# Decoder layer: causal self-attention, masked cross-attention, layer norms, gated feed-forward

A Trainium2 kernel in raw Bass, and a series of changes to it. Each change is traced through the code, then its result is given.

For each of two sequences the kernel runs rotary causal self-attention, cross-attention over 77 context keys, layer norms and a gated feed-forward block. Self-attention walks 48 `STEPS` of four heads: TensorE writes scores into `S_BANK`, ScalarE exponentiates them into `prob`, Pool zeroes the future keys in the diagonal blocks, and TensorE accumulates the values in `Y_BANK`. The row maxima come from separate max units, 24 for each head pair, and reach the score product as extra rows placed by DMA. The turn, rows and y transposes share `R_BANK` (and at first `Y_BANK`) in the order of the list `ROUNDS`. Every engine has its own instruction stream, and counted semaphores, those in `names` cleared at the barrier after each sequence, order the sharing of buffers and banks between engines.

## The inputs

The reference program's inputs, by name, type and shape:

~~~text
x: float32 [2, 1024, 256]
ctx_1024: float32 [2, 77, 256]
mask_SxS2_bf1: bool [1024, 77]
L0_attn_w_qkv: float32 [256, 768]
L0_attn_w_proj: float32 [256, 256]
L0_xattn_Wq: float32 [256, 256]
L0_xattn_bq: float32 [256]
L0_xattn_Wk: float32 [256, 256]
L0_xattn_bk: float32 [256]
L0_xattn_Wv: float32 [256, 256]
L0_xattn_bv: float32 [256]
L0_xattn_Wo: float32 [256, 256]
L0_xattn_bo: float32 [256]
L0_ffn_w1_w: float32 [1024, 256]
L0_ffn_w1_s: float32 [1024]
L0_ffn_w2_w: float32 [1024, 256]
L0_ffn_w2_s: float32 [1024]
L0_ffn_h1_w: float32 [1024, 1024]
L0_ffn_h1_s: float32 [1024]
L0_ffn_h2_w: float32 [1024, 1024]
L0_ffn_h2_s: float32 [1024]
L0_ffn_w3_w: float32 [256, 1024]
L0_ffn_w3_s: float32 [256]
~~~

## The kernel

This version passes the check below. Parts that the changes do not touch are left out, as marked.

~~~python
from contextlib import ExitStack
import numpy as np
import concourse.bass as bass
from concourse import mybir
F32 = mybir.dt.float32
F32R = mybir.dt.float32r
BF16 = mybir.dt.bfloat16
U8 = mybir.dt.uint8
U32 = mybir.dt.uint32
I32 = mybir.dt.int32
ALU = mybir.AluOpType
ACT = mybir.ActivationFunctionType
AXX = mybir.AxisListType.X
P = 128
BATCH, T, D, H, HID, CTX = 2, 1024, 256, 16, 1024, 77
DH = D // H
NT = T // P
KD = D // P
KH = HID // P
NP = H // 2
NG = H // 4
SLOT = 64
MROW = 3 * DH
VW = DH + 1
VROW = H * VW + 16
CP = CTX + 1
CHUNK = 512
NC = T // CHUNK
SCALE = DH ** -0.5
EPS = 1e-5
NEG = -3.0e38
QKBUF = 5
FW = [KD * HID, KD * HID, KH * HID, KH * HID, KH * D]
FO = [sum(FW[:i]) for i in range(6)]
PIECES = 32
PW = FO[5] // PIECES
LOWBITS = 0xFFF
UNITS = [(hh, qt, half) for qt in range(NT) for half in range(1 + qt // 4) for hh in (1, 0)]
NU = len(UNITS)
STEPS = [(g, c, kb) for g in range(NG) for c in range(NC) for kb in range(4 * c + 4)]
LAST = len(STEPS)
NS = LAST // NG
CHUNKS = [(g, c) for g, c, kb in STEPS if kb == 0]
CHUNK_END = [1 + max(s for s in range(LAST) if STEPS[s][:2] == gc) for gc in CHUNKS]
def on_diagonal(s):
    return STEPS[s][2] >= 4 * STEPS[s][1]
def pair_base(p):
    return NS * (p // 2) - (6 if p % 2 == 0 else 0)
def stage_step(p):
    return pair_base(p) - 13
def turn_step(p, i):
    return pair_base(p) - 12 + i
def max_step(p, u):
    return pair_base(p) - 8 + u // 4
def rows_step(p):
    return pair_base(p) - 2
def y_step(n):
    return CHUNK_END[n] + (1 if n % 2 == 0 else 2)
FIRST_STEP = stage_step(0)
FINAL_STEP = y_step(2 * NG - 1)
SHARED = 6
def check_steps(n):
    first = max_step(NP - 1, NU - 1) + 1
    return first + n * (LAST - first) // PIECES
def norm_step(t):
    return (y_step(2 * NG - 2) if t < NT // 2 else FINAL_STEP - NT // 2) + 1 + t
ROUNDS = []
for _s in range(FIRST_STEP, FINAL_STEP + 1):
# ... lines 69 to 71 left out
    if _s == 0:
        EARLY = len(ROUNDS)
ROUND_AT = {r: n for n, r in enumerate(ROUNDS)}
XSTAGE, XTURN, XMAX, XROWS = 8, 7, 6, 5
XLAST = NC * NG
XROUNDS = []
for _s in range(-XSTAGE, XLAST + 2):
# ... lines 79 to 81 left out
    if _s == 0:
        XEARLY = len(XROUNDS)
XROUND_AT = {r: n for n, r in enumerate(XROUNDS)}
XUNITS = [(0, 3), (3, 3), (6, 2)]
XSHARED = 3 * XMAX
XNORM = NG + 2
FFN_STEP = XNORM + NT // 2 + 3
FFN_BANKS = 6
def norm_bank(k, what, t):
    if k == 0:
        if t < NT // 2:
            return {"yt": 0, "proj": 1, "xt": 0, "q": 1}[what]
        return {"yt": 0, "proj": 2, "xt": 4, "q": 6}[what] + t % 2
    return {"yt": 0, "proj": 1, "xt": 0}[what] + (6 if t >= NT // 2 else 0)
def norm_stages(k, s):
    first = [XNORM + t if k else norm_step(t) for t in range(NT)]
    lags = {"yt": 0, "proj": 1, "xt": 3} | ({} if k else {"q": 4})
    return [(what, t) for what, lag in lags.items() for t in range(NT) if first[t] + lag == s]
def bank_before(k, what, t):
    uses = [u for s in range(norm_step(NT - 1) + 5) for u in norm_stages(k, s)]
    uses = [u for u in uses[:uses.index((what, t))] if norm_bank(k, *u) == norm_bank(k, what, t)]
    return uses[-1] if uses else None
def decoder_layer(nc, a):
    with ExitStack() as ctx:
        def sb(name, shape, dt):
            return ctx.enter_context(nc.sbuf_tensor(name, shape, dt))
# ... lines 108 to 114 left out
        bias_v = sb("bias_v", [P, D], F32)
        bias_o = sb("bias_o", [P, D], F32)
        scale_w3 = sb("scale_w3", [P, D], F32)
        scales = sb("scales", [P, 4, KH], F32)
        cos_t = sb("cos_t", [P, NT, DH], F32)
        sin_t = sb("sin_t", [P, NT, DH], F32)
        ident = sb("ident", [P, P], F32)
        ident_bf = sb("ident_bf", [P, P], BF16)
        causal_bf = sb("causal_bf", [P, P], BF16)
        ones = sb("ones", [P, 1], F32)
        minus_half = sb("minus_half", [P, 1], F32)
        xmask_bias = sb("xmask_bias", [P, NT, CP], BF16)
        xmask_t = sb("xmask_t", [P, T], BF16)
        kx_t = sb("kx_t", [P, NP, 2 * CP], F32R)
        vx = sb("vx", [P, VROW], F32)
        tok = sb("tok", [P, NT, D], F32)
        low_bits = sb("low_bits", [P, PW], U32)
        low_max = sb("low_max", [P, 1], F32)
        low_any = sb("low_any", [1, 1], I32)
        max_raw = sb("max_raw", [P, 2, 2, 2, NT], F32)
        max_split = sb("max_split", [P, 2, 2, 2, NT], F32R)
        max_rows = sb("max_rows", [32, 2, P], F32R)
        recip = sb("recip", [P, 16], F32)
        stats = sb("stats", [P, 2, 6], F32)
        mean_var = sb("mean_var", [P, 2, 2], F32)
# ... lines 140 to 142 left out
        def at(name, shape, dt, offset):
            return nc.alloc_sbuf_tensor_at(name, shape, dt, offset=arena + offset)
        O_V, O_QK, O_STAGE, O_T = 0, 9216, 25600, 33792
        O_P = O_T + QKBUF * 8192
        O_Y = O_P + 16384
# ... lines 148 to 174 left out
        bank = [ctx.enter_context(nc.psum_tensor(f"bank{i}", [P, CHUNK], F32)) for i in range(8)]
        def sem(name):
            return ctx.enter_context(nc.semaphore(name))
        w_in, mask_in, ffn_scratch_in, ffn_in = sem("w_in"), sem("mask_in"), sem("ffn_scratch_in"), sem("ffn_in")
        qkv_in = sem("qkv_in")
        set_pool, set_dve = sem("set_pool"), sem("set_dve")
        names = """next_in x_in filled qk_mm v_mm rope_mul rope_add v_evac
            ctx_mm ctx_add ctx_stage ctx_lo ctx_turn ctx_evac
            stage_hi stage_lo round_mm turn_evac rows_evac rows_in0 rows_in1 y_norm
            max_mm max_red max_op score_mm exp_done select_done av_done y_evac
            check_op flag_mm flag_set
            yt_mm yt_evac proj_mm ln_add ln_stats ln_aggr ln_eps ln_rstd ln_done xt_mm xt_evac
            q_mm q_add bo_add x_lo
            xstage_hi xstage_lo xround_mm xturn_evac xrows_evac xrows_in0 xrows_in1 xy_norm
            xmax_mm xmax_red xmax_op xscore_mm xexp_done xmask_dve xmask_pool xav_done xy_evac
            ffn_mm ffn_act ffn_gate act_hi act_lo ffn_out out_done""".split()
        S = {n: sem(n) for n in names}
        first, last = S[names[0]].num, S[names[-1]].num
        assert last - first == len(names) - 1
        def load_sequence(sp, b, arrived):
            sp.dma_start(x_t[:], a["x_t"][bass.ds(b, 1)].rearrange("o (k p) t -> p (o k) t", p=P)).then_inc(arrived, 16)
            sp.dma_start(ctx_t[:], a["ctx_t"][bass.ds(b, 1)].rearrange("o (k p) t -> p (o k) t", p=P)).then_inc(arrived, 16)
            for i, n in enumerate(("w_k", "w_v")):
                sp.dma_start(w_kv[:, i], a[n].rearrange("(k p) n -> p k n", p=P)).then_inc(arrived, 16)
        with nc.Block() as block:
            @block.sync
            def _(sp):
                sp.dma_start(xmask_u8[:], a["mask"].rearrange("(t p) k -> p t k", p=P)).then_inc(mask_in, 16)
                sp.dma_start(xmask_t_u8[:], a["mask_t"]).then_inc(mask_in, 16)
                load_sequence(sp, 0, qkv_in)
                sp.dma_start(w_qkv[:], a["w_qkv"].rearrange("(k p) n -> p k n", p=P)).then_inc(qkv_in, 16)
                sp.dma_start(cos_t[:], a["cos"]).then_inc(qkv_in, 16)
                sp.dma_start(sin_t[:], a["sin"]).then_inc(qkv_in, 16)
            @block.gpsimd
            def _(pool):
                pool.memset(ident[:], 0.0).then_inc(set_pool, 1)
                pool.memset(ident_bf[:], 0.0).then_inc(set_pool, 1)
                pool.memset(causal_bf[:], 0.0).then_inc(set_pool, 1)
                pool.memset(ones[:], 1.0).then_inc(set_pool, 1)
                pool.memset(minus_half[:], -0.5).then_inc(set_pool, 1)
                pool.memset(kx_t[:].bitcast(F32), 0.0).then_inc(set_pool, 1)
                pool.memset(vx[:], 1.0).then_inc(set_pool, 1)
                pool.wait_ge(set_pool, 7)
                for m in (ident, ident_bf):
                    pool.affine_select(out=m[:], in_=m[:], compare_op=ALU.not_equal, fill=1.0, base=0,
                                       pattern=[[-1, P]], channel_multiplier=1).then_inc(set_pool, 1)
                pool.affine_select(out=causal_bf[:], in_=causal_bf[:], compare_op=ALU.is_ge, fill=NEG, base=0,
                                   pattern=[[-1, P]], channel_multiplier=1).then_inc(set_pool, 1)
            @block.vector
            def _(dve):
                dve.memset(xmask_bias[:], 0.0).then_inc(set_dve, 1)
                dve.wait_ge(mask_in, 32)
                dve.wait_ge(set_dve, 1)
                dve.tensor_scalar(xmask_bias[:, :, 0:CTX], xmask_u8[:], 1.0, -NEG, ALU.subtract,
                                  ALU.mult).then_inc(set_dve, 1)
                dve.tensor_copy(xmask_t[0:CTX], xmask_t_u8[:]).then_inc(set_dve, 1)
        with nc.Fori(0, BATCH) as b:
            with nc.Block() as block:
                build_sequence(nc, block, b, dict(locals()), S)
            nc.all_engine_barrier(sems_to_clear=range(first, last + 1))
def build_sequence(nc, block, b, L, S):
    a = L["a"]
    bank, ident, tok, turned, stage, prob = (L[k] for k in ("bank", "ident", "tok", "turned", "stage", "prob"))
    x_t, qk_tok, x_tok, v_sb, y_sb, kx_t, vx = (L[k] for k in ("x_t", "qk_tok", "x_tok", "v_sb", "y_sb", "kx_t", "vx"))
    w_kv, ctx_t, kx_tok = L["w_kv"], L["ctx_t"], L["kx_tok"]
    max_raw, max_split, max_rows, recip = L["max_raw"], L["max_split"], L["max_rows"], L["recip"]
    y_t, x1_t, resid, resid_f, qx_t = L["y_t"], L["x1_t"], L["resid"], L["resid_f"], L["qx_t"]
    x_hl, hid, act_raw, silu_sb, ffn_w, scales = (L[k] for k in ("x_hl", "hid", "act_raw", "silu_sb", "ffn_w", "scales"))
# ... lines 243 to 245 left out
    A_BANK, S_BANK, Y_BANK, R_BANK = bank[0:2], bank[2:6], bank[6], bank[7]
    def round_bank(n, early):
        return Y_BANK if n < early and n % 2 else R_BANK
    def qkt(p, which):
        return turned[p % QKBUF][which]
    def unit_bank(n):
        return bank[n % SHARED] if n < 2 * NU else A_BANK[n % 2]
    def x_unit_bank(n):
        return bank[n % SHARED] if n < XSHARED else A_BANK[n % 2]
    def v_window(v, h):
        return v[:, VW * h:VW * h + 32]
    def consumer(rounds, n, prefix):
        kind = rounds[n][0]
        count = sum(r[0] == kind for r in rounds[:n + 1])
        name = {"turn": "turn_evac", "rows": "rows_evac", "y": "y_norm"}[kind]
        return S[prefix + name], count * (2 if kind == "y" else 1)
    def w_view(i, dtype):
        n = D if i == 4 else HID
        v = ffn_w[:, FO[i]:FO[i + 1]]
        return (v if dtype is F32 else v.bitcast(dtype)).rearrange("p (k n) -> p k n", n=n)
    @block.sync
    def _(sp):
# ... lines 268 to 278 left out
        for p in range(NP):
            if p == 6:
                sp.wait_ge(S["score_mm"], 4 * NS * 2)
                sp.dma_start(x_tok[:], a["x"][bass.ds(b, 1)].rearrange("o (t p) n -> p (o t) n", p=P)).then_inc(S["x_in"], 16)
            sp.wait_ge(S["rows_evac"], p + 1)
            sp.wait_ge(S["turn_evac"], 4 * p + 4)
            sp.wait_ge(S["max_mm"], NU * (p + 1))
            for hh in range(2):
                for r in range(2):
# ... lines 288 to 290 left out
        for p in range(NP):
            sp.wait_ge(S["xrows_evac"], p + 1)
            sp.wait_ge(S["xturn_evac"], 2 * p + 2)
            sp.wait_ge(S["xmax_mm"], 3 * (p + 1))
            for hh in range(2):
                for r in range(2):
                    q0 = 16 * hh + 8 * r
                    row = SLOT * hh + MROW + r
                    sp.dma_start(qx_t[p][row:row + 1, :].bitcast(F32), max_rows[q0:q0 + 8, p % 2, :].bitcast(F32)).then_inc(S[f"xrows_in{p % 2}"], 16)
        with sp.If(b < BATCH - 1):
            sp.wait_ge(S["ffn_mm"], 36 * NC - 4)
            L["load_sequence"](sp, nc.s_assert_within(b + 1, 1, BATCH - 1, skip_runtime_bounds_check_because="the branch is taken below the last sequence alone"), S["next_in"])
            sp.wait_ge(S["next_in"], 16 * 4)
# ... lines 304 to 309 left out
    def _(pe):
# ... lines 311 to 323 left out
        def project_ctx():
            for i in range(2):
                for k in range(KD):
                    m = mm(bank[i][0:CTX, 0:D], ctx_t[:, k], w_kv[:, i, k], start=k == 0, stop=k == KD - 1)
                m.then_inc(S["ctx_mm"], 1)
        def turn_ctx(j):
            if j == 0:
                pe.wait_ge(S["ctx_stage"], 3)
            for q in range(4):
                m = pe.transpose(bank[j][:, P * q:P * q + CTX], ctx_pair(4 * j + q), ident[0:CTX, 0:CTX])
            m.then_inc(S["ctx_turn"], 1)
        def ctx_pair(p):
            return stage[1][0:CTX, 2 * p:2 * p + 2].rearrange("p h a e -> p (h a e)").bitcast(F32)
        def use_round(rounds, at, key, prefix):
            n, early = at[key], XEARLY if prefix else EARLY
            if n >= 1 and n >= early:
                pe.wait_ge(*consumer(rounds, n - 1, prefix))
            if 2 <= n <= early:
                pe.wait_ge(*consumer(rounds, n - 2, prefix))
            return round_bank(n, early)
        def values_bank_free(rounds, early, prefix):
            pe.wait_ge(*consumer(rounds, early - 1, prefix))
            pe.wait_ge(*consumer(rounds, early - 2, prefix))
# ... lines 347 to 356 left out
        def max_unit(p, u):
            n = NU * p + u
            if u == 0:
                pe.wait_ge(S["turn_evac"], 4 * (p + 1))
            ahead = SHARED if p < 2 else 2
            if n >= ahead:
                pe.wait_ge(S["max_red"], n - ahead + 1)
            hh, qt, half = UNITS[u]
            k0, k1 = CHUNK * half, min(CHUNK * (half + 1), P * (qt + 1))
            out, r = unit_bank(n), slice(SLOT * hh, SLOT * (hh + 1))
            diagonal = k1 == P * (qt + 1)
            m = mm(out[:, 0:k1 - k0], qkt(p, 0)[r, P * qt:P * (qt + 1)], qkt(p, 1)[r, k0:k1], start=True, stop=not diagonal)
            if diagonal:
                m = mm(out[:, k1 - k0 - P:k1 - k0], L["ident_bf"][:], L["causal_bf"][:], start=False, stop=True)
            m.then_inc(S["max_mm"], 1)
        def rows(p):
            pe.wait_ge(S["max_op"], 3 * (p + 1))
            out = use_round(ROUNDS, ROUND_AT, ("rows", p, 0), "")
            src = max_split[:, p % 2].rearrange("p h r t -> p (h r t)").bitcast(F32)
            pe.transpose(out[0:32, 0:P], src, ident[:]).then_inc(S["round_mm"], 1)
        def y_turn(n):
            pe.wait_ge(S["y_evac"], n + 1)
            use_round(ROUNDS, ROUND_AT, ("y", n, 0), "")
            for i in range(4):
                m = pe.transpose(R_BANK[:, P * i:P * (i + 1)], y_sb[:, P * i:P * (i + 1)], ident[:])
            m.then_inc(S["round_mm"], 1)
        def score(s, j):
            g, c, kb = STEPS[s]
            if s % NS == 0 and j == 0:
                pe.wait_ge(S["rows_in0"], 64 * (g + 1))
                pe.wait_ge(S["rows_in1"], 64 * (g + 1))
            q0 = max(0, kb - 4 * c) * P
            if s:
                pe.wait_ge(S["exp_done"], 4 * (s - 1) + j + 1)
            elif j == 0:
                pe.wait_ge(S["max_red"], 2 * NU)
            p, r = 2 * g + j // 2, slice(SLOT * (j % 2), SLOT * (j % 2 + 1))
            mm(S_BANK[j][:, 0:CHUNK - q0], qkt(p, 1)[r, P * kb:P * (kb + 1)],
               qkt(p, 0)[r, CHUNK * c + q0:CHUNK * (c + 1)], start=True, stop=True).then_inc(S["score_mm"], 1)
        def values(s):
            g, c, kb = STEPS[s]
            pe.wait_ge(S["exp_done"], 4 * s + 4)
            diag = max(0, kb - 4 * c) if kb >= 4 * c else 0
            if on_diagonal(s):
                pe.wait_ge(S["select_done"], 4 * sum(on_diagonal(i) for i in range(s + 1)))
            n = CHUNKS.index((g, c))
            if s == 0:
# ... lines 404 to 419 left out
        def y_to_features(k, t):
            if t == 0:
                pe.wait_ge(S["xy_norm" if k else "y_norm"], 8 if k else 14)
                pe.wait_ge(S["xmax_red" if k else "max_red"], (3 if k else NU) * NP)
            if t == NT // 2:
                pe.wait_ge(S["xy_norm" if k else "y_norm"], 16)
                pe.wait_ge(S["xy_evac" if k else "exp_done"], XLAST if k else 4 * LAST)
            out = norm_out(k, "yt", t)
            for i in range(KD):
                m = pe.transpose(out[:, P * i:P * (i + 1)], tok[:, t, P * i:P * (i + 1)], ident[:])
            m.then_inc(S["yt_mm"], 1)
        def project_out(k, t):
            pe.wait_ge(S["yt_evac"], NT * k + t + 1)
            out = norm_out(k, "proj", t)
            for i in range(KD):
                m = mm(out[:, 0:D], y_t[t % 2][:, i], L["w_o" if k else "w_proj"][:, i], start=i == 0, stop=i == KD - 1)
            m.then_inc(S["proj_mm"], 1)
        def x_to_features(k, t):
            pe.wait_ge(S["ln_done"], NT * k + t + 1)
            out = norm_out(k, "xt", t)
            for i in range(KD):
                m = pe.transpose(out[:, P * i:P * (i + 1)], tok[:, t, P * i:P * (i + 1)], ident[:])
            m.then_inc(S["xt_mm"], 1)
        def project_q(t):
            pe.wait_ge(S["xt_evac"], t + 1)
            out = norm_out(0, "q", t)
            if t == NT // 2:
                pe.wait_ge(S["y_evac"], 2 * NG)
            for i in range(KD):
                m = mm(out[:, 0:D], x1_t[t % 2][:, i], L["w_q"][:, i], start=i == 0, stop=i == KD - 1)
            m.then_inc(S["q_mm"], 1)
# ... lines 451 to 470 left out
        def x_max(p, u):
# ... lines 472 to 475 left out
            if n >= ahead:
                pe.wait_ge(S["xmax_red"], n - ahead + 1)
            t0, nt = XUNITS[u]
            out = x_unit_bank(n)[:, 0:2 * CP * nt]
            mask = L["xmask_bias"][:, t0:t0 + nt].unsqueeze(2).to_broadcast([P, nt, 2, CP])
            mm(out.rearrange("p (t h k) -> p t h k", h=2, k=CP), L["ident_bf"][:], mask, start=True, stop=False)
            for i in range(nt):
                t = t0 + i
                m = mm(out[:, 2 * CP * i:2 * CP * (i + 1)], qx_t[p][:, P * t:P * (t + 1)], kx_t[:, p], start=False, stop=i == nt - 1)
            m.then_inc(S["xmax_mm"], 1)
        def x_rows(p):
            pe.wait_ge(S["xmax_op"], 2 * (p + 1))
            out = use_round(XROUNDS, XROUND_AT, ("rows", p, 0), "x")
            src = max_split[:, p % 2].rearrange("p h r t -> p (h r t)").bitcast(F32)
            pe.transpose(out[0:32, 0:P], src, ident[:]).then_inc(S["xround_mm"], 1)
        def x_scores(s):
            c, g = divmod(s, NG)
            if c == 0:
                pe.wait_ge(S["xrows_in0"], 64 * (g + 1))
                pe.wait_ge(S["xrows_in1"], 64 * (g + 1))
            if s == 0:
                pe.wait_ge(S["xmax_red"], XSHARED)
            for j in range(4):
                if s:
                    pe.wait_ge(S["xexp_done"], 4 * (s - 1) + j + 1)
                p, hh = 2 * g + j // 2, j % 2
                r = slice(SLOT * hh, SLOT * (hh + 1))
                mm(S_BANK[j][0:CTX, :], kx_t[r, p, CP * hh:CP * hh + CTX],
                   qx_t[p][r, CHUNK * c:CHUNK * (c + 1)], start=True, stop=True).then_inc(S["xscore_mm"], 1)
        def x_values(s):
            g = s % NG
            if s == 0:
                values_bank_free(XROUNDS, XEARLY, "x")
            pe.wait_ge(S["xmask_dve"], 2 * s + 2)
            pe.wait_ge(S["xmask_pool"], 2 * s + 2)
            if s:
                pe.wait_ge(S["xy_evac"], s)
            for j in range(4):
                m = mm(Y_BANK[32 * j:32 * (j + 1), :], v_window(vx[0:CTX], 4 * g + j),
                       prob[4 * (s % 2) + j][0:CTX, :], start=True, stop=True)
            m.then_inc(S["xav_done"], 1)
        def x_y_turn(n):
            pe.wait_ge(S["xy_evac"], n + 1)
            use_round(XROUNDS, XROUND_AT, ("y", n, 0), "x")
            for i in range(4):
                m = pe.transpose(R_BANK[:, P * i:P * (i + 1)], y_sb[:, P * i:P * (i + 1)], ident[:])
            m.then_inc(S["xround_mm"], 1)
# ... lines 523 to 537 left out
            def view(ap):
                return ap if exact else ap.bitcast(F32)
# ... lines 540 to 581 left out
        pe.wait_ge(set_pool, 10)
        pe.wait_ge(set_dve, 3)
        pe.wait_ge(qkv_in, 16 * 7)
        for t in range(NT):
            project_qkv(t)
            if t == 1:
                project_ctx()
            if t == 5:
                turn_ctx(0)
            if t == 6:
                turn_ctx(1)
        pe.wait_ge(S["v_evac"], NT)
        pe.wait_ge(S["rope_mul"], 3 * NT)
        pe.wait_ge(S["ctx_evac"], 4)
        pe.wait_ge(w_in, 16 * 9)
        for s in range(FIRST_STEP, norm_step(NT - 1) + 5):
            units = [(p, u) for p in range(NP) for u in range(NU) if max_step(p, u) == s]
            for j in range(4):
                if 0 <= s < LAST:
                    score(s, j)
                for unit in units[j:j + 1]:
                    max_unit(*unit)
                for kind, i, k in ROUNDS:
                    if kind == "turn" and j == 1 and turn_step(i, k) == s:
                        turn(i, k)
                    if kind == "rows" and j == 1 and rows_step(i) == s:
                        rows(i)
                    if kind == "y" and j == 3 and y_step(i) == s:
                        y_turn(i)
            norm_products(0, s, ("yt", "proj"))
            if 0 <= s - 1 < LAST:
                values(s - 1)
            norm_products(0, s, ("xt", "q"))
        with pe.If(b == 0):
            pe.wait_ge(S["check_op"], PIECES + 3)
            pe.wait_ge(S["q_add"], NT)
            mm(Y_BANK[0:1, 0:1], low_max[:], L["ones"][:], start=True, stop=True).then_inc(S["flag_mm"], 1)
            pe.wait_ge(S["flag_set"], 1)
        pe.wait_ge(S["q_add"], NT)
# ... lines 621 to 645 left out
    def _(act):
        def evac_round(rounds, at, key, prefix, out, name, rows=P, columns=CHUNK):
            act.wait_ge(S[prefix + "round_mm"], at[key] + 1)
            src = round_bank(at[key], XEARLY if prefix else EARLY)[0:rows, 0:columns]
            act.activation(out, src, ACT.Copy).then_inc(S[prefix + name], 1)
        def v_evac(t):
            act.wait_ge(S["v_mm"], t + 1)
            if t == 0:
                act.wait_ge(S["filled"], 3)
            act.activation(v_sb[:, t, 0:H * VW].rearrange("p (h w) -> p h w", w=VW)[:, :, 0:DH],
                           bank[4 + t % 2][:, 0:D].rearrange("p (h e) -> p h e", e=DH), ACT.Copy).then_inc(S["v_evac"], 1)
        def ctx_evac(j):
            act.wait_ge(S["ctx_turn"], j + 1)
            for hh in range(2):
                r = slice(SLOT * hh, SLOT * (hh + 1))
                act.activation(kx_t[r, 4 * j:4 * j + 4, CP * hh:CP * hh + CTX],
                               bank[j][r].rearrange("p (q k) -> p q k", k=P)[:, :, 0:CTX], ACT.Copy).then_inc(S["ctx_evac"], 1)
        def turn_evac(p, i):
            if p >= QKBUF:
                act.wait_ge(S["score_mm"], 4 * NS * ((p - QKBUF) // 2 + 1))
            c = CHUNK * (i % 2)
            evac_round(ROUNDS, ROUND_AT, ("turn", p, i), "", qkt(p, i // 2)[:, c:c + CHUNK], "turn_evac")
        def rows_evac(p):
            if p >= 2:
                act.wait_ge(S[f"rows_in{p % 2}"], 64 * (p // 2))
            evac_round(ROUNDS, ROUND_AT, ("rows", p, 0), "", max_rows[:, p % 2], "rows_evac", 32, P)
        def exps(s, heads):
# ... lines 673 to 676 left out
            for j in heads:
                act.wait_ge(S["score_mm"], 4 * s + j + 1)
                act.activation(prob[4 * (s % 2) + j][:, 0:n], S_BANK[j][:, 0:n], ACT.Exp, scale=SCALE).then_inc(S["exp_done"], 1)
        def yt_evac(k, t):
            n = NT * k + t
# ... lines 682 to 684 left out
            else:
                act.wait_ge(S["score_mm"], 4 * NS * (NG - 1))
            act.activation(y_t[t % 2][:], bank[norm_bank(k, "yt", t)][:, 0:D].rearrange("p (k n) -> p k n", k=KD), ACT.Copy).then_inc(S["yt_evac"], 1)
        def xt_evac(k, t):
            act.wait_ge(S["xt_mm"], NT * k + t + 1)
            if k == 0 and t >= 2:
                act.wait_ge(S["q_mm"], t - 1)
            out = x_hl[0][:, :, P * t:P * (t + 1)] if k else x1_t[t % 2][:]
            act.activation(out, bank[norm_bank(k, "xt", t)][:, 0:D].rearrange("p (k n) -> p k n", k=KD), ACT.Copy).then_inc(S["xt_evac"], 1)
        def norm_evacs(k, s):
            for what, t in norm_stages(k, s):
                if what == "yt":
                    yt_evac(k, t)
                if what == "xt":
                    xt_evac(k, t)
        def x_exps(s):
            if s >= 2:
                act.wait_ge(S["xav_done"], s - 1)
            for j in range(4):
                act.wait_ge(S["xscore_mm"], 4 * s + j + 1)
                act.activation(prob[4 * (s % 2) + j][0:CTX], S_BANK[j][0:CTX, :], ACT.Exp, scale=SCALE).then_inc(S["xexp_done"], 1)
        act.wait_ge(set_pool, 10)
        for t in range(NT):
# ... lines 708 to 761 left out
    def _(dve):
# ... lines 763 to 774 left out
        def ctx_add():
# ... lines 776 to 787 left out
            dve.wait_ge(S["ctx_stage"], 2)
            tt(st[:, :, 1], k, st[:, :, 0].bitcast(F32), ALU.subtract).then_inc(S["ctx_stage"], 1)
        def stage_hi(p):
            if p == 0:
# ... lines 792 to 800 left out
            for i in range(2) if p == 0 else ():
                dve.wait_ge(S["stage_hi"], i + 1)
                src = qk_tok[:, i, p].rearrange("p t (h e) -> p (t h) e", h=2)
                tt(stage[i][:, :, 1 if i else 2], src, stage[i][:, :, 0].bitcast(F32), ALU.subtract).then_inc(S["stage_lo"], 1)
        def reduce_unit(p, u):
            n = NU * p + u
# ... lines 807 to 810 left out
            k = min(CHUNK, P * (qt + 1) - CHUNK * half)
            dve.tensor_reduce(max_raw[:, p % 2, hh, half, qt:qt + 1], unit_bank(n)[:, 0:k], AXX, ALU.max).then_inc(S["max_red"], 1)
        def split_max(p):
            raw, sp = max_raw[:, p % 2], max_split[:, p % 2]
            dve.wait_ge(S["max_red"], NU * (p + 1))
            tt(raw[:, :, 0, 4:NT], raw[:, :, 0, 4:NT], raw[:, :, 1, 4:NT], ALU.max).then_inc(S["max_op"], 1)
            dve.wait_ge(S["max_op"], 3 * p + 1)
            if p >= 2:
                dve.wait_ge(S["round_mm"], ROUND_AT[("rows", p - 2, 0)] + 1)
            dve.tensor_scalar(sp[:, :, 0], raw[:, :, 0], -1.0, None, ALU.mult).then_inc(S["max_op"], 1)
            dve.wait_ge(S["max_op"], 3 * p + 2)
            dve.scalar_tensor_tensor(out=sp[:, :, 1], in0=raw[:, :, 0], scalar=-1.0, in1=sp[:, :, 0].bitcast(F32),
                                     op0=ALU.mult, op1=ALU.subtract).then_inc(S["max_op"], 1)
        def y_evac(n, x=""):
            if n:
                at, rounds = (XROUND_AT, "xround_mm") if x else (ROUND_AT, "round_mm")
                dve.wait_ge(S[rounds], at[("y", n - 1, 0)] + 1)
            dve.wait_ge(S[x + "av_done"], n + 1 if x else CHUNK_END[n])
            dve.tensor_copy(y_sb[:], Y_BANK[:]).then_inc(S[x + "y_evac"], 1)
        def y_norm(n, x=""):
# ... lines 831 to 839 left out
            out = tok[:, 4 * c:4 * c + 4, 4 * DH * g:4 * DH * (g + 1)].rearrange("p i (j e) -> p i j e", e=DH)
            tt(out, y[:, :, :, 0:DH], rc.to_broadcast([P, 4, 4, DH]), ALU.mult).then_inc(S[x + "y_norm"], 1)
        def check_piece(n):
            with dve.If(b == 0):
              if n == 0:
                dve.wait_ge(ffn_in, 16 * 5)
              dve.wait_ge(S["check_op"], n + 1)
              tt(low_bits[:], low_bits[:], ffn_w[:, PW * n:PW * (n + 1)].bitcast(U32), ALU.bitwise_or).then_inc(S["check_op"], 1)
        def ln_stats(n, xr):
            dve.wait_ge(S["ln_add"], n + 1)
            dve.bn_stats(stats[:, n % 2], xr).then_inc(S["ln_stats"], 1)
            dve.wait_ge(S["ln_stats"], n + 1)
            dve.bn_aggr(mean_var[:, n % 2], stats[:, n % 2]).then_inc(S["ln_aggr"], 1)
        def ln_finish(n, xr):
            dve.wait_ge(S["ln_rstd"], n + 1)
            dve.wait_ge(S["ln_aggr"], n + 1)
            dve.tensor_scalar(tok[:, n % NT], xr, mean_var[:, n % 2, 0:1], rstd[:, n % 2], ALU.subtract, ALU.mult).then_inc(S["ln_done"], 1)
        def residual(k, t):
            n = NT * k + t
# ... lines 859 to 861 left out
            dve.wait_ge(S["bo_add"] if k else S["x_in"], t + 1 if k else 16)
            tt(resid[t % 2][:], bank[norm_bank(k, "proj", t)][:, 0:D], x_tok[:, t], ALU.add).then_inc(S["ln_add"], 1)
            ln_stats(n, resid[t % 2][:])
        def q_add(t):
            dve.wait_ge(S["q_mm"], t + 1)
            tt(qk_tok[:, 0, :, t], bank[norm_bank(0, "q", t)][:, 0:D].rearrange("p (a e) -> p a e", a=NP),
               L["bias_q"][:].rearrange("p (a e) -> p a e", a=NP), ALU.add).then_inc(S["q_add"], 1)
        def x_stage_hi(p):
            if p:
                dve.wait_ge(S["xround_mm"], XROUND_AT[("turn", p - 1, 1)] + 1)
            else:
                dve.wait_ge(S["q_add"], NT)
            src = qk_tok[:, 0, p].rearrange("p t (h e) -> p (t h) e", h=2).unsqueeze(2).to_broadcast([P, 2 * NT, 2, DH])
            dve.tensor_copy(stage[0][:, :, 0:2], src).then_inc(S["xstage_hi"], 1)
        def x_reduce(p, u):
            n = 3 * p + u
            if u == 0:
                if p >= 2:
                    dve.wait_ge(S["xmax_op"], 2 * (p - 1))
            dve.wait_ge(S["xmax_mm"], n + 1)
            t0, nt = XUNITS[u]
            src = x_unit_bank(n)[:, 0:2 * CP * nt].rearrange("p (t h k) -> p t h k", h=2, k=CP)[:, :, :, 0:CTX]
            dst = max_raw[:, p % 2, :, 0, t0:t0 + nt].rearrange("p h t -> p t h")
            dve.tensor_reduce(dst, src, AXX, ALU.max).then_inc(S["xmax_red"], 1)
        def x_split_max(p):
            raw, sp = max_raw[:, p % 2], max_split[:, p % 2]
            dve.wait_ge(S["xmax_red"], 3 * (p + 1))
            if p >= 2:
                dve.wait_ge(S["xround_mm"], XROUND_AT[("rows", p - 2, 0)] + 1)
            dve.tensor_scalar(sp[:, :, 0], raw[:, :, 0], -1.0, None, ALU.mult).then_inc(S["xmax_op"], 1)
            dve.wait_ge(S["xmax_op"], 2 * p + 1)
            dve.scalar_tensor_tensor(out=sp[:, :, 1], in0=raw[:, :, 0], scalar=-1.0, in1=sp[:, :, 0].bitcast(F32),
                                     op0=ALU.mult, op1=ALU.subtract).then_inc(S["xmax_op"], 1)
        def x_mask(s):
            for j in range(2):
                dve.wait_ge(S["xexp_done"], 4 * s + j + 1)
                pr = prob[4 * (s % 2) + j][0:CTX]
                tt(pr, pr, L["xmask_t"][0:CTX, CHUNK * (s // NG):CHUNK * (s // NG + 1)], ALU.mult).then_inc(S["xmask_dve"], 1)
        def input_lo(t):
            dve.wait_ge(S["xt_evac"], NT + t + 1)
            sl = slice(P * t, P * (t + 1))
            tt(x_hl[1][:, :, sl], bank[norm_bank(1, "xt", t)][:, 0:D].rearrange("p (k n) -> p k n", k=KD),
               x_hl[0][:, :, sl].bitcast(F32), ALU.subtract).then_inc(S["x_lo"], 1)
        def norm_work(k, s):
            for what, t in norm_stages(k, s):
                if what == "proj":
                    residual(k, t)
            for what, t in norm_stages(k, s - 1):
                if what == "proj":
                    ln_finish(NT * k + t, resid[t % 2][:])
# ... lines 912 to 916 left out
        def hi_part(r, dst):
            dve.tensor_copy(dst, act_raw[r % 3][:]).then_inc(S["act_hi"], 1)
# ... lines 919 to 944 left out
        with dve.If(b == 0):
            dve.wait_ge(S["check_op"], PIECES + 1)
            dve.tensor_scalar(low_bits[:], low_bits[:], LOWBITS, None, ALU.bitwise_and).then_inc(S["check_op"], 1)
            dve.wait_ge(S["check_op"], PIECES + 2)
            dve.tensor_reduce(low_max[:], low_bits[:], AXX, ALU.max).then_inc(S["check_op"], 1)
            dve.wait_ge(S["flag_mm"], 1)
            dve.tensor_copy(low_any[:], Y_BANK[0:1, 0:1]).then_inc(S["flag_set"], 1)
        for s in range(-XSTAGE, FFN_STEP):
            if 0 <= s + XSTAGE < NP:
                x_stage_hi(s + XSTAGE)
            if 0 <= s + XMAX < NP:
                for u in range(3):
                    x_reduce(s + XMAX, u)
                x_split_max(s + XMAX)
            if 0 <= s < XLAST:
                x_mask(s)
            if 0 <= s - 1 < XLAST:
                y_evac(s - 1, "x")
            if 0 <= s - 2 < XLAST:
                y_norm(s - 2, "x")
            norm_work(1, s)
        for c in range(NC):
            for m in range(KH):
                r, n = 24 * c + m, 36 * c + 2 * m + 1
                dve.wait_ge(S["ffn_mm"], n + 1)
                dve.wait_ge(S["ffn_act"], 24 * c + m + 1)
                if r >= 3:
                    dve.wait_ge(S["act_hi"], r - 2)
                    dve.wait_ge(S["act_lo"], r - 2)
                dve.scalar_tensor_tensor(out=act_raw[r % 3][:], in0=bank[n % FFN_BANKS][:], scalar=scales[:, 1, m:m + 1],
                                         in1=silu_sb[:], op0=ALU.mult, op1=ALU.mult).then_inc(S["ffn_gate"], 1)
                dve.wait_ge(S["ffn_gate"], 8 * c + m + 1)
                hi_part(r, hid[0][0][:, m])
# ... lines 978 to 984 left out
            for i in range(5):
                if i < 4:
# ... lines 987 to 990 left out
                    if t >= 2:
                        dve.wait_ge(S["ln_done"], n - 1)
                    tt(xr[:], bank[(36 * c + 32 + i) % FFN_BANKS][:, 0:D], L["scale_w3"][:], ALU.mult).then_inc(S["ffn_out"], 1)
                    dve.wait_ge(S["ffn_out"], t + 1)
                    tt(xr[:], xr[:], tok[:, t], ALU.add).then_inc(S["ln_add"], 1)
                    ln_stats(n, xr[:])
                if i >= 1:
# ... lines 998 to 1000 left out
    def _(pool):
        pt = pool.tensor_tensor
        pool.memset(v_sb[:], 1.0).then_inc(S["filled"], 1)
        pool.memset(stage[0][:, :, 3].bitcast(F32), 0.0).then_inc(S["filled"], 1)
        pool.memset(stage[1][:, :, 3].bitcast(F32), 1.0).then_inc(S["filled"], 1)
        pool.memset(low_bits[:], 0).then_inc(S["check_op"], 1)
        def rope_add(t):
            pool.wait_ge(S["rope_mul"], 3 * (t + 1))
            out = qk_tok[:, :, :, t].rearrange("p a b e -> p (a b) e")
            ra, rb = (r[t % 2][:].rearrange("p (a e) -> p a e", a=2 * NP) for r in (L["rope_a"], L["rope_b"]))
            pt(out, ra, rb, ALU.add).then_inc(S["rope_add"], 1)
        def stage_lo(p):
            for i in range(2):
                pool.wait_ge(S["stage_hi"], 2 * p + i + 1)
                src = qk_tok[:, i, p].rearrange("p t (h e) -> p (t h) e", h=2)
                pt(stage[i][:, :, 1 if i else 2], src, stage[i][:, :, 0].bitcast(F32), ALU.subtract).then_inc(S["stage_lo"], 1)
        def select(s):
            if not on_diagonal(s):
                return
            for j in range(4):
                pool.wait_ge(S["exp_done"], 4 * s + j + 1)
                pr = prob[4 * (s % 2) + j][:, 0:P]
                pool.affine_select(out=pr, in_=pr, compare_op=ALU.is_ge, fill=0.0, base=0,
                                   pattern=[[1, P]], channel_multiplier=-1).then_inc(S["select_done"], 1)
        def ln_rstd(n):
            pool.wait_ge(S["ln_aggr"], n + 1)
            if n >= 2:
                pool.wait_ge(S["ln_done"], n - 1)
            pool.tensor_scalar(var_eps[:, n % 2], mean_var[:, n % 2, 1:2], EPS, None, ALU.add).then_inc(S["ln_eps"], 1)
            pool.wait_ge(S["ln_eps"], n + 1)
            pt(rstd[:, n % 2], var_eps[:, n % 2], L["minus_half"][:], ALU.pow).then_inc(S["ln_rstd"], 1)
        for t in range(NT):
            rope_add(t)
        pool.wait_ge(w_in, 16 * 9)
        for s in range(FIRST_STEP, norm_step(NT - 1) + 5):
            for p in range(1, NP):
# ... lines 1037 to 1041 left out
                if norm_step(t) + 1 == s:
                    ln_rstd(t)
            for t in range(NT):
                if norm_step(t) + 2 == s:
                    pool.wait_ge(S["ln_done"], t + 1)
                    pt(x_tok[:, t], tok[:, t], L["bias_o"][:], ALU.add).then_inc(S["bo_add"], 1)
        for s in range(-XSTAGE, FFN_STEP):
            if 0 <= s + XSTAGE < NP:
                p = s + XSTAGE
                pool.wait_ge(S["xstage_hi"], p + 1)
                src = qk_tok[:, 0, p].rearrange("p t (h e) -> p (t h) e", h=2)
                pt(stage[0][:, :, 2], src, stage[0][:, :, 0].bitcast(F32), ALU.subtract).then_inc(S["xstage_lo"], 1)
            if 0 <= s < XLAST:
                for j in range(2, 4):
                    pool.wait_ge(S["xexp_done"], 4 * s + j + 1)
                    pr = prob[4 * (s % 2) + j][0:CTX]
                    pt(pr, pr, L["xmask_t"][0:CTX, CHUNK * (s // NG):CHUNK * (s // NG + 1)], ALU.mult).then_inc(S["xmask_pool"], 1)
            if 0 <= s - XNORM - 1 < NT:
                ln_rstd(NT + s - XNORM - 1)
        for c in range(NC):
            for r in range(24):
                n = 24 * c + r
                dst = hid[0 if r < 8 or r >= 16 else 1]
                pool.wait_ge(S["act_hi"], n + 1)
                pt(dst[1][:, r % 8], act_raw[n % 3][:], dst[0][:, r % 8].bitcast(F32), ALU.subtract).then_inc(S["act_lo"], 1)
                if c == 0 and FFN_STEP + r - XNORM - 1 < NT:
                    ln_rstd(NT + FFN_STEP + r - XNORM - 1)
            for i in range(4):
                ln_rstd(2 * NT + 4 * c + i)
def rope_tables():
    half = DH // 2
    theta = (np.float32(1.0) / np.float32(10000.0) ** (np.arange(half, dtype=np.float32) / np.float32(half))).astype(np.float32)
    freqs = (np.arange(T, dtype=np.float32)[:, None] * theta[None, :]).astype(np.float32)
    cos = np.repeat(np.cos(freqs), 2, axis=-1).astype(np.float32)
    sin = np.repeat(np.sin(freqs), 2, axis=-1).astype(np.float32)
    sin[:, :half] *= -1
    return [np.ascontiguousarray(t.reshape(NT, P, DH).transpose(1, 0, 2)) for t in (cos, sin)]
def kernel(**inputs):
# ... lines 1080 to 1097 left out
    for name, arr in arrays.items():
        arr = np.ascontiguousarray(arr)
        feeds["in_" + name] = arr
        aps[name] = nc.dram_tensor("in_" + name, arr.shape, mybir.dt.from_np(arr.dtype), kind="ExternalInput").ap()
    for name in ("w1", "w2", "h1", "h2", "w3"):
        aps["scratch_" + name] = nc.dram_tensor("scratch_" + name, arrays[name].shape, F32).ap()
    aps["out"] = nc.dram_tensor("out_0", (BATCH, T, D), F32, kind="ExternalOutput").ap()
# ... lines 1105 to 1108 left out
~~~

## The check

Each version is built for the chip and then run in the instruction-level simulator with its race detector on. The run must end, and the outputs must be finite and agree with the reference within bounds. A version can fail by a data race (a PSUM bank conflict among them), a semaphore race, a deadlock, NaN or inf, wrong values, a read of memory that it has not written, or a refusal by the build. The simulator fills memory that was never written with NaN and refuses most reads of bytes that still belong to an earlier tile.

## Change 1, to the kernel above

~~~diff
--- before.py
+++ after.py
@@ -124,7 +124,7 @@
         ones = sb("ones", [P, 1], F32)
         minus_half = sb("minus_half", [P, 1], F32)
         xmask_bias = sb("xmask_bias", [P, NT, CP], BF16)
-        xmask_t = sb("xmask_t", [P, T], BF16)
+        xmask_bias_t = sb("xmask_bias_t", [P, T], BF16)
         kx_t = sb("kx_t", [P, NP, 2 * CP], F32R)
         vx = sb("vx", [P, VROW], F32)
         tok = sb("tok", [P, NT, D], F32)
@@ -186,7 +186,7 @@
             yt_mm yt_evac proj_mm ln_add ln_stats ln_aggr ln_eps ln_rstd ln_done xt_mm xt_evac
             q_mm q_add bo_add x_lo
             xstage_hi xstage_lo xround_mm xturn_evac xrows_evac xrows_in0 xrows_in1 xy_norm
-            xmax_mm xmax_red xmax_op xscore_mm xexp_done xmask_dve xmask_pool xav_done xy_evac
+            xmax_mm xmax_red xmax_op xscore_mm xexp_done xav_done xy_evac
             ffn_mm ffn_act ffn_gate act_hi act_lo ffn_out out_done""".split()
         S = {n: sem(n) for n in names}
         first, last = S[names[0]].num, S[names[-1]].num
@@ -227,7 +227,7 @@
                 dve.wait_ge(set_dve, 1)
                 dve.tensor_scalar(xmask_bias[:, :, 0:CTX], xmask_u8[:], 1.0, -NEG, ALU.subtract,
                                   ALU.mult).then_inc(set_dve, 1)
-                dve.tensor_copy(xmask_t[0:CTX], xmask_t_u8[:]).then_inc(set_dve, 1)
+                dve.tensor_scalar(xmask_bias_t[0:CTX], xmask_t_u8[:], 1.0, -NEG, ALU.subtract, ALU.mult).then_inc(set_dve, 1)
         with nc.Fori(0, BATCH) as b:
             with nc.Block() as block:
                 build_sequence(nc, block, b, dict(locals()), S)
@@ -500,14 +500,14 @@
                     pe.wait_ge(S["xexp_done"], 4 * (s - 1) + j + 1)
                 p, hh = 2 * g + j // 2, j % 2
                 r = slice(SLOT * hh, SLOT * (hh + 1))
-                mm(S_BANK[j][0:CTX, :], kx_t[r, p, CP * hh:CP * hh + CTX],
-                   qx_t[p][r, CHUNK * c:CHUNK * (c + 1)], start=True, stop=True).then_inc(S["xscore_mm"], 1)
+                q = slice(CHUNK * c, CHUNK * (c + 1))
+                mm(S_BANK[j][0:CTX, :], L["ident_bf"][0:CTX, 0:CTX], L["xmask_bias_t"][0:CTX, q], start=True, stop=False)
+                mm(S_BANK[j][0:CTX, :], kx_t[r, p, CP * hh:CP * hh + CTX], qx_t[p][r, q], start=False, stop=True).then_inc(S["xscore_mm"], 1)
         def x_values(s):
             g = s % NG
             if s == 0:
                 values_bank_free(XROUNDS, XEARLY, "x")
-            pe.wait_ge(S["xmask_dve"], 2 * s + 2)
-            pe.wait_ge(S["xmask_pool"], 2 * s + 2)
+            pe.wait_ge(S["xexp_done"], 4 * s + 4)
             if s:
                 pe.wait_ge(S["xy_evac"], s)
             for j in range(4):
@@ -892,11 +892,6 @@
             dve.wait_ge(S["xmax_op"], 2 * p + 1)
             dve.scalar_tensor_tensor(out=sp[:, :, 1], in0=raw[:, :, 0], scalar=-1.0, in1=sp[:, :, 0].bitcast(F32),
                                      op0=ALU.mult, op1=ALU.subtract).then_inc(S["xmax_op"], 1)
-        def x_mask(s):
-            for j in range(2):
-                dve.wait_ge(S["xexp_done"], 4 * s + j + 1)
-                pr = prob[4 * (s % 2) + j][0:CTX]
-                tt(pr, pr, L["xmask_t"][0:CTX, CHUNK * (s // NG):CHUNK * (s // NG + 1)], ALU.mult).then_inc(S["xmask_dve"], 1)
         def input_lo(t):
             dve.wait_ge(S["xt_evac"], NT + t + 1)
             sl = slice(P * t, P * (t + 1))
@@ -956,8 +951,6 @@
                 for u in range(3):
                     x_reduce(s + XMAX, u)
                 x_split_max(s + XMAX)
-            if 0 <= s < XLAST:
-                x_mask(s)
             if 0 <= s - 1 < XLAST:
                 y_evac(s - 1, "x")
             if 0 <= s - 2 < XLAST:
@@ -1051,11 +1044,6 @@
                 pool.wait_ge(S["xstage_hi"], p + 1)
                 src = qk_tok[:, 0, p].rearrange("p t (h e) -> p (t h) e", h=2)
                 pt(stage[0][:, :, 2], src, stage[0][:, :, 0].bitcast(F32), ALU.subtract).then_inc(S["xstage_lo"], 1)
-            if 0 <= s < XLAST:
-                for j in range(2, 4):
-                    pool.wait_ge(S["xexp_done"], 4 * s + j + 1)
-                    pr = prob[4 * (s % 2) + j][0:CTX]
-                    pt(pr, pr, L["xmask_t"][0:CTX, CHUNK * (s // NG):CHUNK * (s // NG + 1)], ALU.mult).then_inc(S["xmask_pool"], 1)
             if 0 <= s - XNORM - 1 < NT:
                 ln_rstd(NT + s - XNORM - 1)
         for c in range(NC):
~~~

The change masks the cross-attention scores by accumulating `xmask_bias_t` into `S_BANK` through an identity matmul, and drops the multiplies by `xmask_t` and their semaphores. Two things are to be checked: whether the `start=False` score matmul adds onto the bias over all of `S_BANK[j][0:CTX, :]`, and whether `xexp_done` at `4 * s + 4` covers every write to the `prob` tiles `x_values` reads.

`xmask_bias_t` holds (mask - 1) * 3e38: 0 for a kept key, -3e38 for a masked one. Its write is the third `set_dve` increment, and TensorE waits for 3, with `set_pool` at 10 for `ident_bf`. The bias matmul writes `S_BANK[j][0:CTX, :]`, 77 partitions by 512 fp32 columns, one 2 KiB bank. By the Trainium skill's "PSUM — Partial Sum Buffer" page, `start=True` clears the written bits and sets them for these columns, and a following matmul without it adds where they are set. The score matmul names the same output, so all of it is added. Both stand behind the `xexp_done` wait, or at `s == 0` behind `xmax_red` at 18. A masked score scales to about -7.5e37, whose exponential is 0.

`x_exps` raises `xexp_done` four times a step, reaching `4 * s + 4` after all four exponentials of step s. The diff deletes both multiplies, so the exponential is the tile's last write of the step. The next write, in `x_exps(s + 2)`, waits for `xav_done` at s + 1, raised by the last matmul of `x_values(s)`.

Verdict: it passes the check.

Result: the version passed the check.

## Change 2, on top of change 1

~~~diff
--- before.py
+++ after.py
@@ -37,7 +37,7 @@
 LOWBITS = 0xFFF
 UNITS = [(hh, qt, half) for qt in range(NT) for half in range(1 + qt // 4) for hh in (1, 0)]
 NU = len(UNITS)
-STEPS = [(g, c, kb) for g in range(NG) for c in range(NC) for kb in range(4 * c + 4)]
+STEPS = [(g, c, kb) for g in range(NG) for c in ((1, 0) if g < NG - 1 else (0, 1)) for kb in range(4 * c + 4)]
 LAST = len(STEPS)
 NS = LAST // NG
 CHUNKS = [(g, c) for g, c, kb in STEPS if kb == 0]
@@ -892,6 +892,11 @@
             dve.wait_ge(S["xmax_op"], 2 * p + 1)
             dve.scalar_tensor_tensor(out=sp[:, :, 1], in0=raw[:, :, 0], scalar=-1.0, in1=sp[:, :, 0].bitcast(F32),
                                      op0=ALU.mult, op1=ALU.subtract).then_inc(S["xmax_op"], 1)
+        def x_mask(s):
+            for j in range(2):
+                dve.wait_ge(S["xexp_done"], 4 * s + j + 1)
+                pr = prob[4 * (s % 2) + j][0:CTX]
+                tt(pr, pr, L["xmask_t"][0:CTX, CHUNK * (s // NG):CHUNK * (s // NG + 1)], ALU.mult).then_inc(S["xmask_dve"], 1)
         def input_lo(t):
             dve.wait_ge(S["xt_evac"], NT + t + 1)
             sl = slice(P * t, P * (t + 1))
~~~

The change walks chunk 1 before chunk 0 in every group of `STEPS` but the last, and adds a definition of `x_mask` on the vector engine. Two things are to be checked: whether every buffer and semaphore that executed code looks up in `L` and `S` exists, and whether `y_norm` at 14 still covers all of chunk 0 when `y_to_features` starts.

`x_mask` looks up `L["xmask_t"]` and `S["xmask_dve"]`; the version it starts from holds `xmask_bias_t` and a `names` string without `xmask_dve`. Python resolves such lookups when the body is called. The vector loop of that version calls `x_stage_hi`, `x_reduce`, `x_split_max`, `y_evac`, `y_norm` and `norm_work`, so the body emits nothing. `x_values` there waits on `xexp_done`, which `x_exps` raises.

`CHUNKS` becomes (0,1), (0,0), (1,1), (1,0), (2,1), (2,0), (3,0), (3,1), with ends 8, 12, 20, 24, 32, 36, 40, 48. `consumer` counts two `y_norm` increments a round, so 14 means rounds 0 to 6. These include chunk 0 of all four groups, every column of `tok` for t < 4; `t == NT // 2` waits for 16, all eight rounds.

`y_step` moves only for n = 0, 2, 4, from 5, 17, 29 to 9, 21, 33. Steps 9 and 21 also hold a turn, issued at `j == 1` before `y_turn` at `j == 3`. Groups still span 12 steps, so the `score_mm` counts hold, and `values` derives its `select_done` count from `STEPS` itself.

Verdict: it passes the check.

Result: the version passed the check.

## Change 3, to the kernel above

~~~diff
--- before.py
+++ after.py
@@ -506,8 +506,7 @@
             g = s % NG
             if s == 0:
                 values_bank_free(XROUNDS, XEARLY, "x")
-            pe.wait_ge(S["xmask_dve"], 2 * s + 2)
-            pe.wait_ge(S["xmask_pool"], 2 * s + 2)
+            pe.wait_ge(S["xexp_done"], 4 * s + 4)
             if s:
                 pe.wait_ge(S["xy_evac"], s)
             for j in range(4):
~~~

The change makes `x_values` wait on `xexp_done` in place of `xmask_dve` and `xmask_pool`, leaving the mask multiplies where they are. Two things are to be checked: whether the `prob` tiles hold their final values, with no write pending, when `x_values` reads them, and whether the `xav_done` wait in `x_exps` orders its rewrite of `prob` after every earlier access to that tile.

At s = 0 the new wait is met at `xexp_done` 4, after the four exponentials. The same increments release the multiplies: VectorE takes `prob[0]` and `prob[1]` at 1 and 2, and Pool takes `prob[2]` and `prob[3]` at 3 and 4. Pool reports completion in `xmask_pool`, which `x_values` has stopped waiting on; its last `xstage_lo` is raised at s = -1, before the multiplies. The Trainium skill's "Trainium Architecture — The Big Picture" page says engines synchronize only through semaphores. The matmul for j = 2 therefore reads `prob[2][0:CTX, :]` unordered against Pool's `pt(pr, pr, ...)` writing it.

`x_exps(2)` rewrites `prob[0]` to `prob[3]` after `xav_done` reaches 1. That count follows `x_values(0)` but not Pool's multiplies, so Pool's step 0 write is also unordered against the step 2 exponential. This second fault comes later, since `xav_done` needs the racing matmuls first. VectorE's two tiles lose their count too, but `x_mask(0)` precedes `x_reduce(7, u)` in its loop, whose `xmax_red` `x_max` consumes. Pool's tile has no such count, and its weights can be summed unmasked.

Verdict: it fails with a data race.

Result: the version failed with a data race.

~~~text
RaceCondition: Single-core race (core 0)
READ(prob2_67) without proper synchronization with prior op WRITE(prob2_67) which is Pool instruction #203, but this READ is only synchronized with Pool instructions through #202.
Prior Instruction I-7189 :  PL TensorTensor wait:S[xexp_done]>=3 out=[dt.float32@prob2_67_set:[[512, 77], [1, 512]]] in=[dt.float32@prob2_67_set:[[512, 77], [1, 512]], dt.bfloat16@xmask_t_set:[[1024, 77], [1, 512]]] op=AluOpType.mult  update:S[xmask_pool]++1
Current Instruction I-2253 :  PE Matmult out=[dt.float32@bank6_set+32768:[[512, 32], [1, 512]]] in=[dt.float32@prob2_67_set:[[512, 77], [1, 512]], dt.float32@vx_set+34:[[288, 77], [1, 32]]] start_tensor_calc=True stop_tensor_calc=True tile_size=(128, 32) tile_position=(0, 64) 
~~~
